# A change to a kernel

A Trainium2 kernel in Tile. Each change is traced through the code before it is run; then its result is given, and at the end why.

## The inputs

The reference program's inputs, by name, type and shape:

~~~text
x: float32 [2, 128, 256, 256]
L0_conv_W_qkv: float32 [384, 128]
L0_conv_W_out: float32 [128, 128]
L0_conv_rel_height: float32 [23, 32]
L0_conv_rel_width: float32 [23, 32]
L1_conv_w1: float32 [128, 128, 5, 1]
L1_conv_w3: float32 [128, 1, 3, 1]
L1_conv_w4: float32 [128, 3, 1, 8]
~~~

## The kernel

This version passes the check below. Parts that the changes do not touch are left out, as marked.

~~~python
from contextlib import ExitStack
import numpy as np
import concourse.bass as bass
import concourse.tile as tile
from concourse import mybir
from concourse._compat import with_exitstack
F32 = mybir.dt.float32
I32 = mybir.dt.int32
AF = mybir.ActivationFunctionType
ALU = mybir.AluOpType
AX = mybir.AxisListType
PSUM = bass.MemoryType.PSUM
DRAM = bass.MemoryType.DRAM
PE = mybir.EngineType.PE
P = 128
W = 256
HEADS = 4
DH = 32
NREL = 23
# ... lines 20 to 26 stand in the diff
    ident = np.eye(P, dtype=np.float32)
    gavg = np.zeros((P, P), np.float32)
    for g in range(P // 4):
        gavg[4 * g : 4 * g + 4, 4 * g : 4 * g + 4] = 0.25
    kb = np.zeros((HEADS, 32, 6, 10), np.float32)
    for c in range(10):
        kb[:, c, :, c] = 1.0
    for r in range(6):
        kb[:, 10 + r, r, :] = 1.0
    kb[:, 16, :, 6:] = NEG
    kb[:, 17, :, :4] = NEG
# ... lines 38 to 48 stand in the diff
    return {
        "c_ident": ident,
        "c_sel": sel.reshape(P, P),
# ... lines 52 to 58 stand in the diff
        self.nc, self.glob, self.small, self.gavg, self.ns = nc, glob, small, gavg, ns
    def new(self, name, tag):
        return self.glob.tile([P, self.ns * 4, 6], F32, tag=tag, name=name)
    def chunk(self, st, n, t):
        for c in range(t.shape[1] // 2):
            self.nc.vector.bn_stats(
                st[:, n + c, :], t[:, 2 * c : 2 * c + 2, :].rearrange("p a w -> p (a w)")
            )
    def group(self, st, ps_pool, name):
        nc, glob, small, gavg = self.nc, self.glob, self.small, self.gavg
        mv = small.tile([P, 2], F32, tag="mv", name=f"mv_{name}")
        nc.vector.bn_aggr(mv, st.rearrange("p n k -> p (n k)"))
        pm = ps_pool.tile([P, 512], F32, tag="pj", name=f"pm_{name}")
        nc.tensor.matmul(pm[:, 0:1], gavg, mv[:, 0:1], start=True, stop=True)
        mean = glob.tile([P, 1], F32, tag=f"mean_{name}", name=f"mean_{name}")
        nc.vector.tensor_copy(mean, pm[:, 0:1])
        d = small.tile([P, 1], F32, tag="d", name=f"d_{name}")
        nc.vector.tensor_sub(d, mv[:, 0:1], mean)
        q = small.tile([P, 1], F32, tag="q", name=f"q_{name}")
        nc.vector.tensor_mul(q, d, d)
        nc.vector.tensor_add(q, q, mv[:, 1:2])
        pv = ps_pool.tile([P, 512], F32, tag="pj", name=f"pv_{name}")
        nc.tensor.matmul(pv[:, 0:1], gavg, q, start=True, stop=True)
        v = small.tile([P, 1], F32, tag="v", name=f"v_{name}")
        nc.vector.tensor_scalar(v, pv[:, 0:1], 1e-5, None, ALU.add)
        sd = small.tile([P, 1], F32, tag="sd", name=f"sd_{name}")
        nc.scalar.activation(sd, v, AF.Sqrt)
        r0 = small.tile([P, 1], F32, tag="r0", name=f"r0_{name}")
        nc.vector.reciprocal(r0, sd)
        nc.vector.tensor_mul(r0, r0, v)
        nc.vector.tensor_add(r0, r0, sd)
        nc.vector.tensor_scalar(r0, r0, 0.5, None, ALU.mult)
# ... lines 91 to 97 stand in the diff
    NS = H // 8
    NU = 2 * NB * NS
    with ExitStack() as l0:
        cst = l0.enter_context(tc.tile_pool(name="f_cst", bufs=1))
        ps_pj = l0.enter_context(tc.tile_pool(name="f_pj", bufs=2, space=PSUM))
        ps_s = l0.enter_context(tc.tile_pool(name="f_s", bufs=1, space=PSUM))
        ps_o = l0.enter_context(tc.tile_pool(name="f_o", bufs=1, space=PSUM))
        def cload(name, src, shape):
            t = cst.tile(shape, F32, tag=f"f_{name}", name=f"f_{name}")
            nc.sync.dma_start(t, src)
# ... lines 108 to 116 stand in the diff
        wvT = wqkvT[:, 2 * P : 3 * P]
        xn = [cst.tile([P, 2, 2, XC, 6], F32, tag=f"f_xn{i}", name=f"f_xn{i}") for i in range(2)]
        kt = [
            [cst.tile([P, 2, XC, 6], F32, tag=f"f_kt{r}{i}", name=f"f_kt{r}{i}") for i in range(2)]
            for r in range(2)
        ]
        vt = [
# ... lines 124 to 138 stand in the diff
                norm.chunk(st_x[0], 4 * s, t)
# ... lines 140 to 146 stand in the diff
            norm.chunk(st_x[b], 2 * c, t)
        def load_rows(k):
            b, s = divmod(k, NS)
            t = rawp.tile([P, 10, W], F32, tag="raw", name=f"f_raw_{k}")
            n = min(10, H - 8 * s)
            nc.sync.dma_start(t[:, 0:n, :], x[b, :, 8 * s : 8 * s + n, :])
            raws[k] = t
        def normalise(k):
            b, s = divmod(k, NS)
            if s == 0:
                norms[b] = norm.group(st_x[b], ps_pj, f"x{b}")
                st_y[b] = norm.new(f"st_y{b}", tags[(2 * b + 2) % 3])
                if b + 1 < NB:
                    st_x[b + 1] = norm.new(f"st_x{b + 1}", tags[(2 * b + 1) % 3])
            mean, rstd = norms[b]
            cur, prev = xn[k % 2], xn[(k + 1) % 2]
            cells = cur.rearrange("p r c j i -> p (r c) j i")
            if s == 0:
                nc.gpsimd.memset(cells[:, :, :, 0:1], 0.0)
                lo = 0
            else:
# ... lines 168 to 170 left out
                lo = 1
            hi = min(10, H - 8 * s) // 2
            rows = raws[k].rearrange("p (i r) (j c) -> p c r j i", r=2, c=2)
            for c in range(2):
                nc.vector.tensor_scalar(
                    cur[:, :, c, 1:129, 1 + lo : 1 + hi], rows[:, c, :, :, lo:hi], mean, rstd,
                    ALU.subtract, ALU.mult,
                )
            if hi < 5:
                nc.gpsimd.memset(cells[:, :, :, 1 + hi : 6], 0.0)
        def keys(u):
# ... lines 182 to 285 stand in the diff
            if half == 0:
                x1s[0] = x1p.tile([P, 4, W], F32, tag="x1", name=f"f_x1_{u}")
            x1 = x1s[0]
            py = ps_pj.tile([P, 512], F32, tag="pj", name=f"f_py_{u}_{half}")
            nc.tensor.matmul(py, woT, ots.pop((u, half)), start=True, stop=True)
            for c in range(2):
                cols = slice(P * half + c, P * half + P, 2)
                nc.vector.tensor_tensor(
                    x1[:, :, cols],
                    py[:, 256 * c : 256 * c + 256].rearrange("p (m t) -> p t m", t=4),
                    raws[k][:, r:8:2, cols], ALU.add,
                )
            if half == 1:
                nc.gpsimd.dma_start(x1_d[b][s][:, r:8:2, :], x1)
# ... lines 300 to 341 stand in the diff
    NS = H // 8
    with ExitStack() as l1:
        cst = l1.enter_context(tc.tile_pool(name="f_l1c", bufs=1))
        rawp = l1.enter_context(tc.tile_pool(name="f_raw1", bufs=4))
        tp = l1.enter_context(tc.tile_pool(name="f_t1", bufs=2))
        wk = l1.enter_context(tc.tile_pool(name="f_wk1", bufs=2))
        ps_pj = l1.enter_context(tc.tile_pool(name="f_ps_pj1", bufs=1, space=PSUM))
        ps_a = l1.enter_context(tc.tile_pool(name="f_ps_a", bufs=2, space=PSUM))
        ps_g = l1.enter_context(tc.tile_pool(name="f_ps_g", bufs=1, space=PSUM))
        ps_b = l1.enter_context(tc.tile_pool(name="f_ps_b", bufs=1, space=PSUM))
        w1 = cst.tile([P, 5, P], F32, tag="w1", name="w1")
        nc.sync.dma_start(w1, io["w1T"])
        w3 = cst.tile([P, 3], F32, tag="w3", name="w3")
        nc.sync.dma_start(w3, io["w3"])
        w4 = cst.tile([P, 3, 32], F32, tag="w4", name="w4")
        nc.sync.dma_start(w4, io["w4g"])
        sel = cst.tile([P, P], F32, tag="sel", name="sel")
        nc.sync.dma_start(sel, io["c_sel"])
        xn = [cst.tile([P, 12, 260], F32, tag=f"xm{i}", name=f"xm{i}") for i in range(2)]
        for i in range(2):
            nc.gpsimd.memset(xn[i], 0.0)
        raws = {}
        def load_rows1(b, s):
            if s == 0:
                pre = rawp.tile([P, 8, W], F32, tag="raw", name=f"raw1_{b}_pre")
                nc.sync.dma_start(pre[:, 5:8, :], x1_d[b][0][:, 0:3, :])
                raws[b, -1] = pre
            t = rawp.tile([P, 8, W], F32, tag="raw", name=f"raw1_{b}_{s}")
            nc.sync.dma_start(t[:, 0:5, :], x1_d[b][s][:, 3:8, :])
            if s + 1 < NS:
                nc.sync.dma_start(t[:, 5:8, :], x1_d[b][s + 1][:, 0:3, :])
            raws[b, s] = t
        def normalise1(b, s, k, mean, rstd):
            cur, prev = xn[k % 2], xn[(k + 1) % 2]
            if s == 0:
                nc.gpsimd.memset(cur[:, 0:1, :], 0.0)
                nc.vector.tensor_scalar(
                    cur[:, 1:4, 2 : 2 + W], raws[b, -1][:, 5:8, :], mean, rstd, ALU.subtract, ALU.mult
                )
            else:
                nc.gpsimd.tensor_copy(cur[:, 0:4, :], prev[:, 8:12, :])
            n = 8 if s + 1 < NS else 5
            nc.vector.tensor_scalar(
                cur[:, 4 : 4 + n, 2 : 2 + W], raws[b, s][:, 0:n, :], mean, rstd, ALU.subtract, ALU.mult
# ... lines 386 to 388 left out
        norms = {}
# ... lines 390 to 397 left out
        for k in range(NB * NS):
            b, s = divmod(k, NS)
            xt = xn[k % 2]
            t1 = tp.tile([P, 10, W], F32, tag="t1", name=f"t1_{k}")
            if s == 0:
                nc.gpsimd.memset(t1[:, 0:1, :], 0.0)
                pa = ps_a.tile([P, 512], F32, tag="a", name=f"a_{k}_first")
# ... lines 405 to 415 left out
            for j in (2, 4, 6, 8):
                n = 1 if j == 8 and s + 1 == NS else 2
                pa = ps_a.tile([P, 512], F32, tag="a", name=f"a_{k}_{j}")
# ... lines 419 to 424 left out
            pg = ps_g.tile([P, 512], F32, tag="g", name=f"g_{k}")
            for tap in range(3):
                for j in range(4):
                    nc.tensor.matmul(
                        pg[32 * j : 32 * j + 32, :], w4[:, tap, :],
                        xt[:, 2 * j + 1 : 2 * j + 3, 2 * tap : 2 * tap + W],
                        start=tap == 0, stop=tap == 2,
                    )
            t4 = wk.tile([P, 512], F32, tag="t4", name=f"t4_{k}")
            nc.scalar.copy(t4, pg)
            t3 = wk.tile([P, 8, W], F32, tag="t3", name=f"t3_{k}")
            nc.scalar.activation(t3, t1[:, 0:8, :], AF.Copy, scale=w3[:, 0:1])
            for tap in (1, 2):
                nc.vector.scalar_tensor_tensor(
                    t3, t1[:, tap : tap + 8, :], w3[:, tap : tap + 1], t3, ALU.mult, ALU.add
                )
            y = wk.tile([P, 8, W], F32, tag="y", name=f"y_{k}")
            for j in range(4):
                pb = ps_b.tile([P, 512], F32, tag=f"b{j}", name=f"b_{k}_{j}")
# ... lines 444 to 450 left out
            nc.gpsimd.tensor_tensor(y[:, 0:3, :], y[:, 0:3, :], raws[b, s - 1][:, 5:8, :], ALU.add)
            nc.gpsimd.tensor_tensor(y[:, 3:8, :], y[:, 3:8, :], raws[b, s][:, 0:5, :], ALU.add)
            nc.gpsimd.dma_start(out[b, :, 8 * s : 8 * s + 8, :], y)
            del raws[b, s - 1]
            if k + 1 < NB * NS:
                start_strip(k + 1)
def kernel_body(tc, io, out):
    nc = tc.nc
    NB, _, H, _ = io["x"].shape
    NS = H // 8
    with ExitStack() as ctx:
        glob = ctx.enter_context(tc.tile_pool(name="f_glob", bufs=1))
        dram = ctx.enter_context(tc.tile_pool(name="f_dram", bufs=1, space=DRAM))
        small = ctx.enter_context(tc.tile_pool(name="f_small", bufs=4))
        gavg = glob.tile([P, P], F32, tag="f_gavg", name="f_gavg")
        nc.sync.dma_start(gavg, io["c_gavg"])
        x1_d = [
            [dram.tile([P, 8, W], F32, tag=f"f_x1_{b}_{s}", name=f"f_x1_{b}_{s}") for s in range(NS)]
            for b in range(NB)
        ]
# ... lines 471 to 496 stand in the diff
        nc.tensor.matmul(total[0:1, 0:1], both, ones, start=True, stop=True)
        good = glob.tile([1, 1], I32, tag="good", name="good")
        nc.vector.tensor_copy(good, total[0:1, 0:1])
    return good
@with_exitstack
def tile_halo_attention_then_conv(ctx: ExitStack, tc: tile.TileContext, io, out):
    nc = tc.nc
    x = io["x"]
    NB, _, H, _ = x.shape
    NS = H // 8
    glob = ctx.enter_context(tc.tile_pool(name="glob", bufs=1))
    dram = ctx.enter_context(tc.tile_pool(name="dram", bufs=1, space=DRAM))
    small = ctx.enter_context(tc.tile_pool(name="small", bufs=4))
    def load(name, src, shape):
        t = glob.tile(shape, F32, tag=name, name=name)
        nc.sync.dma_start(t, src)
        return t
    ident = load("ident", io["c_ident"], [P, P])
    gavg = load("gavg", io["c_gavg"], [P, P])
    x1_d = [
        [dram.tile([P, 8, W], F32, tag=f"x1_{b}_{s}", name=f"x1_{b}_{s}") for s in range(NS)]
        for b in range(NB)
    ]
    def new_stats(name, tag):
        return glob.tile([P, NS * 4, 6], F32, tag=tag, name=name)
# ... lines 522 to 524 left out
    def group_norm(st, ps_pool, name):
        mv = small.tile([P, 2], F32, tag="mv", name=f"mv_{name}")
        nc.vector.bn_aggr(mv, st.rearrange("p n k -> p (n k)"))
        pm = ps_pool.tile([P, 512], F32, tag="pj", name=f"pm_{name}")
        nc.tensor.matmul(pm[:, 0:1], gavg, mv[:, 0:1], start=True, stop=True)
        mean = glob.tile([P, 1], F32, tag=f"mean_{name}", name=f"mean_{name}")
        nc.vector.tensor_copy(mean, pm[:, 0:1])
        d = small.tile([P, 1], F32, tag="d", name=f"d_{name}")
        nc.vector.tensor_sub(d, mv[:, 0:1], mean)
        q = small.tile([P, 1], F32, tag="q", name=f"q_{name}")
        nc.vector.tensor_mul(q, d, d)
        nc.vector.tensor_add(q, q, mv[:, 1:2])
        pv = ps_pool.tile([P, 512], F32, tag="pj", name=f"pv_{name}")
        nc.tensor.matmul(pv[:, 0:1], gavg, q, start=True, stop=True)
        v = small.tile([P, 1], F32, tag="v", name=f"v_{name}")
# ... lines 540 to 550 left out
    st_x, st_y = {0: new_stats("st_x0", "st0")}, {}
    with ExitStack() as l0:
        cst = l0.enter_context(tc.tile_pool(name="l0c", bufs=1))
        ps_pj = l0.enter_context(tc.tile_pool(name="ps_pj", bufs=3, space=PSUM))
        ps_s = l0.enter_context(tc.tile_pool(name="ps_s", bufs=2, space=PSUM))
        ps_t = l0.enter_context(tc.tile_pool(name="ps_t", bufs=1, space=PSUM))
        ps_o = l0.enter_context(tc.tile_pool(name="ps_o", bufs=1, space=PSUM))
        def cload(name, src, shape):
            t = cst.tile(shape, F32, tag=name, name=name)
            nc.sync.dma_start(t, src)
            return t
# ... lines 562 to 566 left out
        wkT = wqkvT[:, P : 2 * P]
        wvT = wqkvT[:, 2 * P : 3 * P]
        wb = cst.tile([P, 4, 8, HEADS, 32], F32, tag="wb", name="wb")
        xn = [cst.tile([P, 12, XW], F32, tag=f"xn{i}", name=f"xn{i}") for i in range(2)]
        kt = [cst.tile([P, 4, 6, 130], F32, tag=f"kt{i}", name=f"kt{i}") for i in range(2)]
# ... lines 572 to 575 left out
        vt = [cst.tile([P, 4, HEADS, 33], F32, tag=f"vt{i}", name=f"vt{i}") for i in range(3)]
# ... lines 577 to 589 left out
        sp = setup.enter_context(tc.tile_pool(name="setup", bufs=1))
        wq_nat = sp.tile([P, P], F32, tag="wq_nat", name="wq_nat")
        nc.sync.dma_start(wq_nat, io["w_q"])
        relT = sp.tile([P, 2 * NREL], F32, tag="relT", name="relT")
        nc.sync.dma_start(relT, io["relT"])
        g_rel = sp.tile([P, HEADS, 2 * NREL], F32, tag="g_rel", name="g_rel")
        for h in range(HEADS):
            pg = ps_pj.tile([P, 512], F32, tag="pj", name=f"pg_{h}")
# ... lines 598 to 603 left out
        for t1 in range(4):
# ... lines 605 to 618 left out
        x1p = l0.enter_context(tc.tile_pool(name="x1", bufs=3))
        wk = l0.enter_context(tc.tile_pool(name="wk", bufs=2))
        def stats_chunk(b, c):
            t = rawp.tile([P, 4, W], F32, tag="sx", name=f"sx_{b}_{c}", bufs=2)
            nc.sync.dma_start(t, x[b, :, 4 * c : 4 * c + 4, :])
            chunk_stats(st_x[b], 2 * c, t)
        raws = {}
        def load_rows(b, s):
            if s == 0:
                pre = rawp.tile([P, 2, W], F32, tag="pre", name=f"raw_{b}_pre", bufs=1)
                nc.sync.dma_start(pre, x[b, :, 0:2, :])
                raws[b, -1] = pre
            t = rawp.tile([P, 8, W], F32, tag="raw", name=f"raw_{b}_{s}")
            n = min(8, H - 8 * s - 2)
            nc.sync.dma_start(t[:, 0:n, :], x[b, :, 8 * s + 2 : 8 * s + 2 + n, :])
            raws[b, s] = t
        def normalise(b, s, k, mean, rstd):
            cur, prev = xn[k % 2], xn[(k + 1) % 2]
            if s == 0:
                nc.gpsimd.memset(cur[:, 0:2, :], 0.0)
                nc.vector.tensor_scalar(
                    cur[:, 2:4, 2 : 2 + W], raws[b, -1], mean, rstd, ALU.subtract, ALU.mult
                )
            else:
                nc.gpsimd.tensor_copy(cur[:, 0:4, 0:260], prev[:, 8:12, 0:260])
            n = min(8, H - 8 * s - 2)
            nc.vector.tensor_scalar(
                cur[:, 4 : 4 + n, 2 : 2 + W], raws[b, s][:, 0:n, :], mean, rstd, ALU.subtract, ALU.mult
            )
            if n < 8:
                nc.gpsimd.memset(cur[:, 4 + n : 12, :], 0.0)
        def keys(b, s, k):
            cur, prev = kt[k % 2], kt[(k + 1) % 2]
            xt = xn[k % 2]
            if s > 0:
                nc.gpsimd.tensor_copy(cur[:, :, 0:2, :], prev[:, :, 4:6, :])
            for ab in range(4):
                r, c = ab // 2, ab % 2
                for lo, hi in ((0, 2), (2, 6)) if s == 0 else ((2, 6),):
                    n = hi - lo
                    pk = ps_pj.tile([P, 512], F32, tag="pj", name=f"pk_{k}_{ab}_{lo}")
                    nc.tensor.matmul(
                        pk[:, : n * P], wkT, xt[:, 2 * lo + r : 2 * hi : 2, 2 + c : 2 + W : 2],
                        start=True, stop=True,
                    )
                    nc.scalar.copy(
                        cur[:, ab, lo:hi, 1:129], pk[:, : n * P].rearrange("p (r c) -> p r c", c=P)
                    )
# ... lines 667 to 671 left out
        def biases(k):
            xv = xn[k % 2].rearrange("p r (k c) -> p r c k", c=16)
            for t1 in range(4):
                pa = ps_pj.tile([P, 512], F32, tag="pj", name=f"pa_{k}_{t1}")
                for v in range(8):
                    col = 2 + 8 * (v // 4) + 2 * (v % 4)
                    c, k0 = col % 16, col // 16
                    nc.tensor.matmul(
                        pa[:, 64 * v : 64 * v + 64],
                        wb[:, t1, v].rearrange("p h r -> p (h r)"),
                        xv[:, 2 + 2 * t1 : 4 + 2 * t1, c : c + 2, k0 : k0 + NPAIR],
                        start=True, stop=True,
                    )
                for h in range(HEADS):
                    nc.scalar.copy(
                        abd[32 * h : 32 * h + 16, :, :, h, t1, :].rearrange("p k n v -> p (k n) v"),
                        pa[32 * h : 32 * h + 16, :].rearrange("p (v m) -> p m v", v=8),
                    )
        def queries(k, ab):
            r, c = ab // 2, ab % 2
            pq = ps_pj.tile([P, 512], F32, tag="pj", name=f"pq_{k}_{ab}")
            nc.tensor.matmul(
                pq, wq_s, xn[k % 2][:, 2 + r : 10 : 2, 2 + c : 2 + W : 2], start=True, stop=True
            )
            for h in range(HEADS):
                nc.scalar.copy(
                    qbd[ab % 2][32 * h : 32 * h + 32, :, h].rearrange("p n t v -> p t n v"),
                    pq[32 * h : 32 * h + 32, :].rearrange("p (t n v) -> p t n v", t=4, v=8),
                )
        def values(i):
            k, g = divmod(i, 8)
            ab, half = divmod(g, 2)
            pv = ps_pj.tile([P, 512], F32, tag="pj", name=f"pv_{i}")
            for j in range(8):
                r0 = 64 * (j % 2)
                nc.tensor.matmul(
                    pv[r0 : r0 + 60, P * (j // 2) : P * (j // 2) + P],
                    xu[ab % 2][:, 8 * half + j].rearrange("p r c -> p (r c)"), wvT, start=True, stop=True,
                )
            for r0 in (0, 64):
                (nc.vector.tensor_copy if r0 else nc.scalar.copy)(
                    vt[i % 3][r0 : r0 + 60, :, :, 0:32],
                    pv[r0 : r0 + 60, :].rearrange("p (j h d) -> p j h d", j=4, h=HEADS),
                )
        def scores(i):
            k, g = divmod(i, 8)
            ab, half = divmod(g, 2)
            ps = ps_s.tile([P, 8, 64], F32, tag="s", name=f"s_{i}")
            for j in range(8):
                c0 = 8 * (8 * half + j)
                dst = ps[:, j, 0:60]
                nc.tensor.matmul(
                    dst, qbd[ab % 2][:, 8 * half + j].rearrange("p h t v -> p (h t v)"),
                    kt[k % 2][:, ab, :, c0 : c0 + 10], start=True, stop=False,
                )
                nc.tensor.matmul(
                    dst, abd[:, ab, 8 * half + j].rearrange("p h t v -> p (h t v)"), kb,
                    start=False, stop=True,
                )
            mx = wk.tile([P, 8, 1], F32, tag="mx", name=f"mx_{i}")
            nc.vector.tensor_reduce(mx, ps[:, :, 0:60], AX.X, ALU.max)
            p = pt[i % 3]
            nc.vector.tensor_tensor(p[:, :, 0:60], ps[:, :, 0:60], mx.to_broadcast([P, 8, 60]), ALU.subtract)
            nc.scalar.activation(p[:, :, 0:60], p[:, :, 0:60], AF.Exp)
        pts = {}
# ... lines 737 to 747 left out
        po = {}
        def attend(i):
            half = i % 2
            if half == 0:
                for par in range(2):
                    po[par] = ps_o.tile([P, 8, 33], F32, tag=f"o{par}", name=f"o_{i}_{par}")
            t = pts.pop(i)
            v = vt[i % 3]
            for j in range(4):
                for par in range(2):
                    r0 = 64 * par
                    for h in range(HEADS):
                        nc.tensor.matmul(
                            po[par][32 * h : 32 * h + 32, 4 * half + j, :],
                            t[r0 : r0 + 60, j, 32 * h : 32 * h + 32],
                            v[r0 : r0 + 60, j, h, :],
                            start=True, stop=True,
                        )
        ots = {}
        def head_outputs(i):
            on = wk.tile([P, 8, 2, 32], F32, tag="on", name=f"on_{i}", bufs=1)
            for par in range(2):
                rc = wk.tile([P, 8, 1], F32, tag="rc", name=f"rc_{i}_{par}")
                nc.vector.reciprocal(rc, po[par][:, :, 32:33])
                nc.vector.tensor_tensor(
                    on[:, :, par, :], po[par][:, :, 0:32], rc.to_broadcast([P, 8, 32]), ALU.mult
                )
            ot = wk.tile([P, 512], F32, tag="ot", name=f"ot_{i}")
            nc.vector.transpose(ot, on.rearrange("p a b d -> p (a b d)"))
            ots[i] = ot
        x1s = {}
# ... lines 779 to 786 left out
            py = ps_pj.tile([P, 512], F32, tag="pj", name=f"py_{i}")
# ... lines 788 to 801 left out
        norms = {}
# ... lines 803 to 811 left out
        last = NB * NS * 8
# ... lines 813 to 842 left out
    with ExitStack() as l1:
        cst = l1.enter_context(tc.tile_pool(name="l1c", bufs=1))
        rawp = l1.enter_context(tc.tile_pool(name="raw1", bufs=4))
        tp = l1.enter_context(tc.tile_pool(name="t1", bufs=2))
        wk = l1.enter_context(tc.tile_pool(name="wk1", bufs=2))
        ps_pj = l1.enter_context(tc.tile_pool(name="ps_pj1", bufs=1, space=PSUM))
        ps_a = l1.enter_context(tc.tile_pool(name="ps_a", bufs=3, space=PSUM))
# ... lines 850 to 856 left out
        xn = [cst.tile([P, 12, 260], F32, tag=f"xm{i}", name=f"xm{i}") for i in range(2)]
        for i in range(2):
            nc.gpsimd.memset(xn[i], 0.0)
        raws = {}
# ... lines 861 to 870 left out
        def normalise1(b, s, k, mean, rstd):
            cur, prev = xn[k % 2], xn[(k + 1) % 2]
# ... lines 873 to 885 left out
        norms = {}
# ... lines 887 to 894 left out
        for k in range(NB * NS):
            b, s = divmod(k, NS)
            xt = xn[k % 2]
            t1 = tp.tile([P, 10, W], F32, tag="t1", name=f"t1_{k}")
            if s == 0:
                nc.gpsimd.memset(t1[:, 0:1, :], 0.0)
                pa = ps_a.tile([P, 512], F32, tag="a", name=f"a_{k}_first")
# ... lines 902 to 906 left out
                nc.scalar.copy(t1[:, 1, :], pa[:, 0:W])
            else:
                nc.gpsimd.tensor_copy(t1[:, 0:2, :], t1s[k - 1][:, 8:10, :])
            t1s[k] = t1
            if s + 1 == NS:
                nc.gpsimd.memset(t1[:, 9:10, :], 0.0)
            for j in (2, 4, 6, 8):
                n = 1 if j == 8 and s + 1 == NS else 2
                pa = ps_a.tile([P, 512], F32, tag="a", name=f"a_{k}_{j}")
                for tap in range(5):
                    nc.tensor.matmul(
                        pa[:, : n * W], w1[:, tap, :], xt[:, j - 2 + tap : j - 2 + tap + n, 2 : 2 + W],
                        start=tap == 0, stop=tap == 4,
                    )
                nc.scalar.copy(t1[:, j : j + n, :].rearrange("p r w -> p (r w)"), pa[:, : n * W])
            t3 = wk.tile([P, 8, W], F32, tag="t3", name=f"t3_{k}")
            nc.scalar.activation(t3, t1[:, 0:8, :], AF.Copy, scale=w3[:, 0:1])
            for tap in (1, 2):
                nc.vector.scalar_tensor_tensor(
                    t3, t1[:, tap : tap + 8, :], w3[:, tap : tap + 1], t3, ALU.mult, ALU.add
                )
            y = wk.tile([P, 8, W], F32, tag="y", name=f"y_{k}")
            for j in range(0, 8, 2):
                pb = ps_b.tile([P, 512], F32, tag="b", name=f"b_{k}_{j}")
                for tap in range(3):
                    nc.tensor.matmul(
                        pb, w4[:, tap, :], xt[:, j + 1 : j + 3, 2 * tap : 2 * tap + W],
# ... lines 934 to 938 left out
                )
            nc.gpsimd.tensor_tensor(y[:, 0:3, :], y[:, 0:3, :], raws[b, s - 1][:, 5:8, :], ALU.add)
            nc.gpsimd.tensor_tensor(y[:, 3:8, :], y[:, 3:8, :], raws[b, s][:, 0:5, :], ALU.add)
            nc.gpsimd.dma_start(out[b, :, 8 * s : 8 * s + 8, :], y)
            del raws[b, s - 1]
            if k + 1 < NB * NS:
                start_strip(k + 1)
def lay_out(inputs):
    c = np.ascontiguousarray
    w_qkv = np.asarray(inputs["L0_conv_W_qkv"])
# ... lines 949 to 963 stand in the diff
        "w_qkvT": c(w_qkv.T),
# ... lines 965 to 972 stand in the diff
        "w4g": c(np.pad(w4, ((0, 0), (0, 0), (0, 32 - w4.shape[-1])))),
        **host_constants(),
    }
def kernel(**inputs):
    import concourse.bacc as bacc
    from concourse.bass_utils import run_bass_kernel_spmd
    arrays = lay_out(inputs)
    nc = bacc.Bacc("TRN2", target_bir_lowering=False, num_devices=1)
    io = {
# ... lines 982 to 985 left out
    with tile.TileContext(nc) as tc:
        kernel_body(tc, io, out)
    r = run_bass_kernel_spmd(nc, [{f"in_{n}": a for n, a in arrays.items()}], core_ids=[0])
    return r.results[0]["out"]
~~~

## The check

Each version is built for the chip and then run in the instruction-level simulator with its race detector on. The run must end, and the outputs must be finite and agree with the reference within bounds. A version can fail by a data race, a semaphore race, a deadlock, NaN or inf, wrong values, a read of memory that it has not written, or a refusal by the build. The simulator fills memory that was never written with NaN and refuses most reads of bytes that still belong to an earlier tile. Tile gives a tile its slot at its first write; tiles of one tag take their slots in the order in which the code first writes them, while other ready work may be reordered; a deadlock over slots is found when the kernel is built.

## Change 1, to the kernel above

~~~diff
--- before.py
+++ after.py
@@ -20,7 +20,7 @@
 SCALE = DH ** -0.5
 NEG = -1.0e30
 NPAIR = 16
-XC = 130
+XC = 131
 XW = 272
 DEN_LOW, DEN_HIGH = 1.0e-24, 1.0e36
 def host_constants():
@@ -38,11 +38,22 @@
     flag = np.zeros((2, 4 * NPAIR * 4, 2, 4), np.float32)
     flag[0, :, 0] = 1.0
     flag[1, :, 1] = 1.0
-    mask = np.full((2, 64, 2), NEG, np.float32)
-    for key in range(60):
-        c = key // 6
-        mask[:, key, 0] = 0.0 if c < 6 else NEG
-        mask[:, key, 1] = 0.0 if c >= 4 else NEG
+    hot = np.zeros((HEADS, 32, 64), np.float32)
+    for key in range(64):
+        j, i = divmod(key, 6)
+        if key < 60:
+            if j < 6:
+                hot[:, j, key] = 1.0
+            if j >= 4:
+                hot[:, 6 + j - 4, key] = 1.0
+            hot[:, 12 + i, key] = 1.0
+        hot[:, 18, key] = 0.0 if j < 6 else NEG
+        hot[:, 19, key] = 0.0 if 4 <= j < 10 else NEG
+    keep = np.zeros((HEADS, 32, 2, 2), np.float32)
+    for e in range(2):
+        keep[:, 6 * e : 6 * e + 6, e, 0] = 1.0
+        keep[:, 12:18, e, 0] = 1.0
+        keep[:, 18 + e, e, 1] = 1.0
     sel = np.zeros((4, 32, P), np.float32)
     for ch in range(P):
         sel[:, ch % 8, ch] = 1.0
@@ -52,7 +63,8 @@
         "c_gavg": gavg,
         "c_kb": kb.reshape(P, 60),
         "c_flag": flag.reshape(2, 4 * NPAIR, 32),
-        "c_mask": mask.reshape(P, 2),
+        "c_hot": hot.reshape(P, 64),
+        "c_keep": keep.reshape(P, 4),
     }
 class Norms:
     def __init__(self, nc, glob, small, gavg, ns):
@@ -91,7 +103,7 @@
         rstd = glob.tile([P, 1], F32, tag=f"rstd_{name}", name=f"rstd_{name}")
         nc.vector.reciprocal(rstd, r0)
         return mean, rstd
-def attention_fast(tc, io, x1_d, norm, st_x, st_y, tags, rc_all):
+def attention_fast(tc, io, x1_d, norm, st_x, st_y, tags, ends):
     nc = tc.nc
     x = io["x"]
     NB, _, H, _ = x.shape
@@ -108,9 +120,8 @@
             return t
         wqkvT = cload("wqkvT", io["w_qkvT"], [P, 3 * P])
         woT = cload("woT", io["w_outT"], [P, P])
-        mask = cload("mask", io["c_mask"], [P, 2])
-        rw = cload("rw", io["rw"], [P, 8, 60])
-        rh = cload("rh", io["rh"], [P, 4, 60])
+        hot = cload("hot", io["c_hot"], [P, 64])
+        keep = cload("keep", io["c_keep"], [P, 4])
         wq_s = cst.tile([P, P], F32, tag="f_wq_s", name="f_wq_s")
         nc.scalar.mul(wq_s, wqkvT[:, 0:P], SCALE)
         wkT = wqkvT[:, P : 2 * P]
@@ -124,15 +135,36 @@
             cst.tile([P, NPAIR, HEADS, 33], F32, tag=f"f_vt{i}", name=f"f_vt{i}") for i in range(2)
         ]
         sc = [ps_s.tile([P, 512], F32, tag=f"s{h}", name=f"f_s{h}") for h in range(HEADS)]
+        wb = cst.tile([P, 4, 4, HEADS, 32], F32, tag="f_wb", name="f_wb")
         for i in range(2):
             nc.gpsimd.memset(xn[i], 0.0)
             for r in range(2):
                 nc.gpsimd.memset(kt[r][i], 0.0)
             nc.gpsimd.memset(vt[i], 1.0)
-        for h in range(HEADS):
-            nc.vector.memset(sc[h], 0.0)
+        nc.gpsimd.memset(wb, 0.0)
         with ExitStack() as setup:
             sp = setup.enter_context(tc.tile_pool(name="f_setup", bufs=6))
+            wq_nat = sp.tile([P, P], F32, tag="wq_nat", name="f_wq_nat", bufs=1)
+            nc.sync.dma_start(wq_nat, io["w_q"])
+            relT = sp.tile([P, 2 * NREL], F32, tag="relT", name="f_relT", bufs=1)
+            nc.sync.dma_start(relT, io["relT"])
+            g_rel = sp.tile([P, HEADS, 2 * NREL], F32, tag="g_rel", name="f_g_rel", bufs=1)
+            for h in range(HEADS):
+                pg = ps_pj.tile([P, 512], F32, tag="pj", name=f"f_pg_{h}")
+                nc.tensor.matmul(
+                    pg[:, : 2 * NREL], wq_nat[32 * h : 32 * h + 32, :],
+                    relT[32 * h : 32 * h + 32, :], start=True, stop=True,
+                )
+                nc.scalar.mul(g_rel[:, h, :], pg[:, : 2 * NREL], SCALE)
+            for t in range(4):
+                o = 11 - 2 * t
+                nc.scalar.copy(wb[:, t, 0, :, 0:6], g_rel[:, :, o : o + 11 : 2])
+                nc.scalar.copy(wb[:, t, 0, :, 6:12], g_rel[:, :, o : o + 11 : 2])
+                for t1 in range(1, 4):
+                    nc.scalar.copy(wb[:, t, t1, :, 0:12], wb[:, t, 0, :, 0:12])
+                o = NREL + 11 - 2 * t
+                for t2 in range(4):
+                    nc.scalar.copy(wb[:, t2, t, :, 12:18], g_rel[:, :, o : o + 11 : 2])
             for s in range(NS):
                 t = sp.tile([P, 8, W], F32, tag="sx", name=f"f_sx_0_{s}")
                 nc.sync.dma_start(t, x[0, :, 8 * s : 8 * s + 8, :])
@@ -140,7 +172,7 @@
         rawp = l0.enter_context(tc.tile_pool(name="f_raw", bufs=4))
         x1p = l0.enter_context(tc.tile_pool(name="f_x1", bufs=2))
         wk = l0.enter_context(tc.tile_pool(name="f_wk", bufs=2))
-        raws, norms, qs, pts, ots, x1s, po = {}, {}, {}, {}, {}, {}, {}
+        raws, norms, qs, cfs, pts, ots, x1s, pos, rcs = ({} for _ in range(9))
         def stats_chunk(b, c):
             t = rawp.tile([P, 4, W], F32, tag="sx", name=f"f_sx_{b}_{c}", bufs=2)
             nc.sync.dma_start(t, x[b, :, 4 * c : 4 * c + 4, :])
@@ -182,104 +214,129 @@
             k, r = divmod(u, 2)
             s = k % NS
             cur, prev, xt = kt[r][k % 2], kt[r][(k + 1) % 2], xn[k % 2]
+            def part(c, lo, hi):
+                n = hi - lo
+                pk = ps_pj.tile([P, 512], F32, tag="pj", name=f"f_pk_{u}_{c}_{lo}")
+                nc.tensor.matmul(
+                    pk[:, : n * P], wkT, xt[:, r, c, 1:129, lo:hi], start=True, stop=True
+                )
+                nc.scalar.copy(
+                    cur[:, c, 1:129, lo:hi], pk[:, : n * P].rearrange("p (j i) -> p j i", i=n)
+                )
             if s > 0:
                 nc.gpsimd.tensor_copy(cur[:, :, :, 0:2], prev[:, :, :, 4:6])
-            for c in range(2):
-                for lo, hi in ((0, 2), (2, 6)) if s == 0 else ((2, 6),):
-                    n = hi - lo
-                    pk = ps_pj.tile([P, 512], F32, tag="pj", name=f"f_pk_{u}_{c}_{lo}")
-                    nc.tensor.matmul(
-                        pk[:, : n * P], wkT, xt[:, r, c, 1:129, lo:hi], start=True, stop=True
-                    )
-                    nc.scalar.copy(
-                        cur[:, c, 1:129, lo:hi], pk[:, : n * P].rearrange("p (j i) -> p j i", i=n)
-                    )
+            parts = [(c, 0, 2) for c in range(2)] if s == 0 else []
+            return [lambda p=p: part(*p) for p in parts + [(c, 2, 6) for c in range(2)]]
         def queries(u):
             k, r = divmod(u, 2)
             q = wk.tile([P, 2, 512], F32, tag="q", name=f"f_q_{u}")
             qs[u] = q
-            for c in range(2):
+            def part(c):
                 pq = ps_pj.tile([P, 512], F32, tag="pj", name=f"f_pq_{u}_{c}")
                 nc.tensor.matmul(
                     pq, wq_s, xn[k % 2][:, r, c, 1:129, 1:5], start=True, stop=True
                 )
                 nc.scalar.copy(q[:, c, :], pq)
-        def values(u):
+            return [lambda c=c: part(c) for c in range(2)]
+        def coefficients(k, t2):
+            if t2 == 0:
+                cfs[k] = wk.tile([P, 2, 2, 512], F32, tag="cf", name=f"f_cf_{k}")
+            cf = cfs[k].rearrange("p r c (n e b t) -> p e b t (r c n)", e=2, b=4, t=4)
+            pa = ps_pj.tile([P, 512], F32, tag="pj", name=f"f_pa_{k}_{t2}")
+            def part(t1):
+                nc.tensor.matmul(
+                    pa[:, P * t1 : P * t1 + P], wb[:, t2, t1].rearrange("p h x -> p (h x)"),
+                    xn[k % 2][:, :, :, 1 + t2 : 129 : 4, 1 + t1], start=True, stop=True,
+                )
+                if t1 == 3:
+                    for e in range(2):
+                        nc.scalar.activation(
+                            cf[:, e, t2], pa.rearrange("p (t m e) -> p e t m", t=4, e=2)[:, e],
+                            AF.Identity, bias=keep[:, 2 * e + 1 : 2 * e + 2],
+                            scale=keep[:, 2 * e : 2 * e + 1],
+                        )
+            return [lambda t=t: part(t) for t in range(4)]
+        def values(u, j):
             k, r = divmod(u, 2)
-            xt = xn[k % 2]
-            for j in range(4):
-                pv = ps_pj.tile([P, 512], F32, tag="pj", name=f"f_pv_{u}_{j}")
-                for n in range(4):
+            xt = xn[k % 2].rearrange("p r c j i -> p r c (j i)")
+            pv = ps_pj.tile([P, 512], F32, tag="pj", name=f"f_pv_{u}_{j}")
+            def part(n):
+                for c in range(2):
+                    o = 48 * (4 * j + n)
+                    nc.tensor.matmul(
+                        pv[64 * c : 64 * c + 64, P * n : P * n + P], xt[:, r, c, o : o + 64], wvT,
+                        start=True, stop=True,
+                    )
+                if n == 3:
+                    nc.scalar.copy(
+                        vt[u % 2][:, 4 * j : 4 * j + 4, :, 0:32],
+                        pv.rearrange("p (n h d) -> p n h d", n=4, h=HEADS),
+                    )
+            return [lambda n=n: part(n) for n in range(4)]
+        def biases(u):
+            k, r = divmod(u, 2)
+            for h in range(HEADS):
+                rows = slice(32 * h, 32 * h + 32)
+                for c in range(2):
+                    nc.tensor.matmul(
+                        sc[h][64 * c : 64 * c + 64, :], hot[rows, :], cfs[k][rows, r, c, :],
+                        start=True, stop=False, skip_group_check=True,
+                    )
+        def scores(u, g):
+            k, r = divmod(u, 2)
+            heads = (2 * g, 2 * g + 1)
+            keys_k = kt[r][k % 2].rearrange("p c j i -> p c (j i)")
+            def part(n):
+                for h in heads:
+                    rows = slice(32 * h, 32 * h + 32)
                     for c in range(2):
-                        col = 8 * (4 * j + n)
                         nc.tensor.matmul(
-                            pv[64 * c : 64 * c + 60, P * n : P * n + P],
-                            xt[:, r, c, col : col + 10].rearrange("p j i -> p (j i)"), wvT, start=True, stop=True,
+                            sc[h][64 * c : 64 * c + 64, 32 * n : 32 * n + 32],
+                            keys_k[rows, c, 48 * n : 48 * n + 64], qs[u][rows, c, 32 * n : 32 * n + 32],
+                            start=False, stop=n == NPAIR - 1, skip_group_check=True,
                         )
-                for c in range(2):
-                    (nc.scalar.copy if c and j > 1 else nc.vector.tensor_copy)(
-                        vt[u % 2][64 * c : 64 * c + 60, 4 * j : 4 * j + 4, :, 0:32],
-                        pv[64 * c : 64 * c + 60].rearrange("p (n h d) -> p n h d", n=4, h=HEADS),
-                    )
-        def scores(u):
-            k, r = divmod(u, 2)
-            q = qs.pop(u).rearrange("p c (n v t) -> p c n v t", n=NPAIR, v=8)
-            lanes = [(h, c) for h in range(HEADS) for c in range(2)]
-            def lane(h, c):
-                return (
-                    sc[h][64 * c : 64 * c + 60].rearrange("p (n v t) -> p n v t", n=NPAIR, v=8),
-                    q[32 * h : 32 * h + 32, c],
-                    slice(32 * h, 32 * h + 32),
-                )
-            def mm(out, w, m, start, stop):
-                nc.tensor.matmul(out, w, m, start=start, stop=stop, skip_group_check=True)
-            for v in range(8):
-                for h, c in lanes:
-                    o, m, rows = lane(h, c)
-                    mm(o[:, :, v], rw[rows, v, :], m[:, :, v], v == 0, False)
-            for t in range(4):
-                for h, c in lanes:
-                    o, m, rows = lane(h, c)
-                    mm(o[:, :, :, t], rh[rows, t, :], m[:, :, :, t], False, False)
-            for n in range(NPAIR):
-                for h, c in lanes:
-                    o, m, rows = lane(h, c)
-                    keys_n = kt[r][k % 2][rows, c, 8 * n : 8 * n + 10].rearrange("p j i -> p (j i)")
-                    mm(o[:, n], keys_n, m[:, n], False, n == NPAIR - 1)
-        def numerators(u):
-            p = wk.tile([P, HEADS, 512], F32, tag="p", name=f"f_p_{u}")
-            pts[u] = p
-            for h in range(HEADS):
-                for e in range(2):
-                    nc.scalar.activation(
-                        p[:, h].rearrange("p (n e q) -> p n e q", e=2, q=16)[:, :, e],
-                        sc[h].rearrange("p (n e q) -> p n e q", e=2, q=16)[:, :, e],
-                        AF.Exp, bias=mask[:, e : e + 1],
-                    )
+                if n == NPAIR - 1:
+                    if g == 0:
+                        pts[u] = wk.tile([P, HEADS, 512], F32, tag="p", name=f"f_p_{u}")
+                    for h in heads:
+                        nc.scalar.activation(pts[u][:, h], sc[h], AF.Exp)
+            return [lambda n=n: part(n) for n in range(NPAIR)]
         def attend(u, half):
-            for c in range(2):
-                po[c] = ps_o.tile([P, 8, 33], F32, tag=f"o{c}", name=f"f_o_{u}_{half}_{c}")
             p, v = pts[u], vt[u % 2]
-            for n in range(8):
+            po = [
+                ps_o.tile([P, 8, 33], F32, tag=f"o{c}", name=f"f_o_{u}_{half}_{c}")
+                for c in range(2)
+            ]
+            def part(n):
                 m = 8 * half + n
                 for c in range(2):
-                    rows = slice(64 * c, 64 * c + 60)
+                    rows = slice(64 * c, 64 * c + 64)
                     for h in range(HEADS):
                         nc.tensor.matmul(
                             po[c][32 * h : 32 * h + 32, n, :], p[rows, h, 32 * m : 32 * m + 32],
                             v[rows, m, h, :], start=True, stop=True,
                         )
-        def head_outputs(u, half):
+                if n == 7:
+                    head_outputs(u, half, po)
+            return [lambda n=n: part(n) for n in range(8)]
+        def head_outputs(u, half, po):
+            k, r = divmod(u, 2)
+            if (r, half) == (0, 0):
+                rcs[0] = wk.tile([P, 8, 8, 1], F32, tag="rc", name=f"f_rc_{k}")
             on = wk.tile([P, 2, 8, 32], F32, tag="on", name=f"f_on_{u}_{half}")
             for c in range(2):
-                rc = rc_all[:, 2 * (2 * u + half) + c]
+                rc = rcs[0][:, 4 * r + 2 * half + c]
                 nc.vector.reciprocal(rc, po[c][:, :, 32:33])
                 nc.vector.tensor_tensor(
                     on[:, c], po[c][:, :, 0:32], rc.to_broadcast([P, 8, 32]), ALU.mult
                 )
-            ot = wk.tile([P, 512], F32, tag=f"ot{half}", name=f"f_ot_{u}_{half}")
+            ot = wk.tile([P, 512], F32, tag=f"ot{half}", name=f"f_ot_{u}_{half}", bufs=1)
             nc.vector.transpose(ot, on.rearrange("p c n d -> p (c n d)"))
             ots[u, half] = ot
+            if (r, half) == (1, 1):
+                flat = rcs[0].rearrange("p a b c -> p (a b c)")
+                nc.vector.tensor_reduce(ends[:, 0, k : k + 1], flat, AX.X, ALU.max)
+                nc.vector.tensor_reduce(ends[:, 1, k : k + 1], flat, AX.X, ALU.min)
         def project(u, half):
             k, r = divmod(u, 2)
             b, s = divmod(k, NS)
@@ -300,42 +357,54 @@
                 norm.chunk(st_y[b], 4 * s + 2 * r, x1)
                 if r == 1:
                     del raws[k]
+        def merge(small, large):
+            done = 0
+            for i, f in enumerate(small):
+                f()
+                upto = (i + 1) * len(large) // len(small)
+                for g in large[done:upto]:
+                    g()
+                done = upto
+            for g in large[done:]:
+                g()
         load_rows(0)
         load_rows(1)
         with tc.manual_schedule(engines={PE}):
             normalise(0)
-            keys(0)
-            queries(0)
-            values(0)
-            for u in range(NU + 1):
+            merge(keys(0) + queries(0), [])
+            for t2 in range(4):
+                merge(coefficients(0, t2), [])
+            for u in range(NU + 2):
                 k, r = divmod(u, 2)
                 b, s = divmod(k, NS)
-                if u < NU:
-                    if r == 0:
-                        if k + 2 < NB * NS:
-                            load_rows(k + 2)
-                        if k + 1 < NB * NS:
-                            normalise(k + 1)
-                    scores(u)
-                    numerators(u)
-                    if b + 1 < NB and s + 1 < NS:
-                        stats_chunk(b + 1, 2 * s + r)
-                        if u < 2:
-                            stats_chunk(b + 1, 2 * NS - 2 + u)
-                if u + 1 < NU:
-                    values(u + 1)
-                if u > 0:
-                    project(u - 1, 0)
-                    project(u - 1, 1)
-                if u < NU:
-                    attend(u, 0)
-                    head_outputs(u, 0)
-                    if u + 1 < NU:
-                        queries(u + 1)
-                        keys(u + 1)
-                    attend(u, 1)
-                    head_outputs(u, 1)
-                    del pts[u]
+                now, last = u < NU, 0 < u <= NU
+                more = now and k + 1 < NB * NS
+                if now and r == 0:
+                    if k + 2 < NB * NS:
+                        load_rows(k + 2)
+                    if more:
+                        normalise(k + 1)
+                if now and b + 1 < NB and s + 1 < NS:
+                    stats_chunk(b + 1, 2 * s + r)
+                    if u < 2:
+                        stats_chunk(b + 1, 2 * NS - 2 + u)
+                if now:
+                    biases(u)
+                    merge(scores(u, 0), values(u, 0) + (queries(u + 1) if u + 1 < NU else []))
+                merge(
+                    attend(u - 1, 0) if last else [],
+                    ([lambda: project(u - 2, 1)] if u > 1 else []) + (values(u, 1) if now else [])
+                    + (coefficients(k + 1, 2 * r) if more else []),
+                )
+                if now:
+                    merge(scores(u, 1), values(u, 2) + (keys(u + 1) if u + 1 < NU else []))
+                    del qs[u]
+                merge(
+                    attend(u - 1, 1) if last else [],
+                    ([lambda: project(u - 1, 0)] if last else []) + (values(u, 3) if now else [])
+                    + (coefficients(k + 1, 2 * r + 1) if more else []),
+                )
+                pts.pop(u - 1, None)
 def convolutions_fast(tc, io, x1_d, norm, st_y, out):
     nc = tc.nc
     NB, _, H, _ = io["x"].shape
@@ -471,26 +540,25 @@
         norm = Norms(nc, glob, small, gavg, NS)
         tags = ("f_st0", "f_st1", "f_st2")
         st_x, st_y = {0: norm.new("f_st_x0", tags[0])}, {}
-        rc_all = glob.tile([P, 8 * NB * NS, 8, 1], F32, tag="rc_all", name="rc_all")
-        attention_fast(tc, io, x1_d, norm, st_x, st_y, tags, rc_all)
-        good = in_range(tc, glob, rc_all)
+        ends = glob.tile([P, 2, NB * NS], F32, tag="f_ends", name="f_ends")
+        attention_fast(tc, io, x1_d, norm, st_x, st_y, tags, ends)
+        good = in_range(tc, glob, ends)
         convolutions_fast(tc, io, x1_d, norm, st_y, out)
         count = nc.values_load(good, min_val=0, max_val=P)
     with tc.If(count < P):
         tile_halo_attention_then_conv(tc, io, out)
-def in_range(tc, glob, rc_all):
+def in_range(tc, glob, ends):
     nc = tc.nc
     with ExitStack() as ctx:
         sp = ctx.enter_context(tc.tile_pool(name="f_range", bufs=1))
         ps = ctx.enter_context(tc.tile_pool(name="f_range_ps", bufs=1, space=PSUM))
-        flat = rc_all.rearrange("p a b c -> p (a b c)")
-        ends = sp.tile([P, 2], F32, tag="ends", name="ends")
-        nc.vector.tensor_reduce(ends[:, 0:1], flat, AX.X, ALU.max)
-        nc.vector.tensor_reduce(ends[:, 1:2], flat, AX.X, ALU.min)
-        nc.vector.tensor_scalar(ends[:, 0:1], ends[:, 0:1], 1.0 / DEN_LOW, None, ALU.is_le)
-        nc.vector.tensor_scalar(ends[:, 1:2], ends[:, 1:2], 1.0 / DEN_HIGH, None, ALU.is_ge)
+        span = sp.tile([P, 2], F32, tag="span", name="span")
+        nc.vector.tensor_reduce(span[:, 0:1], ends[:, 0, :], AX.X, ALU.max)
+        nc.vector.tensor_reduce(span[:, 1:2], ends[:, 1, :], AX.X, ALU.min)
+        nc.vector.tensor_scalar(span[:, 0:1], span[:, 0:1], 1.0 / DEN_LOW, None, ALU.is_le)
+        nc.vector.tensor_scalar(span[:, 1:2], span[:, 1:2], 1.0 / DEN_HIGH, None, ALU.is_ge)
         both = sp.tile([P, 1], F32, tag="both", name="both")
-        nc.vector.tensor_mul(both, ends[:, 0:1], ends[:, 1:2])
+        nc.vector.tensor_mul(both, span[:, 0:1], span[:, 1:2])
         ones = sp.tile([P, 1], F32, tag="ones", name="ones")
         nc.vector.memset(ones, 1.0)
         total = ps.tile([P, 512], F32, tag="total", name="total")
@@ -949,15 +1017,6 @@
     rel = np.concatenate(
         [np.asarray(inputs["L0_conv_rel_width"]).T, np.asarray(inputs["L0_conv_rel_height"]).T], axis=1
     )
-    rw = np.zeros((DH, 8, 10, 6), np.float32)
-    rh = np.zeros((DH, 4, 10, 6), np.float32)
-    for v in range(8):
-        for j in range(10):
-            if 0 <= 11 + 2 * (j - v) < NREL:
-                rw[:, v, j, :] = rel[:, 11 + 2 * (j - v)][:, None]
-    for t1 in range(4):
-        for j in range(6):
-            rh[:, t1, :, j] = rel[:, NREL + 11 + 2 * (j - t1)][:, None]
     w4 = np.asarray(inputs["L1_conv_w4"])[:, :, 0, :]
     return {
         "x": c(np.asarray(inputs["x"])),
@@ -965,8 +1024,6 @@
         "w_q": c(w_qkv[:P]),
         "w_outT": c(np.asarray(inputs["L0_conv_W_out"]).T),
         "relT": c(np.tile(rel, (HEADS, 1))),
-        "rw": c(np.tile(rw.reshape(1, DH, 8, 60), (HEADS, 1, 1, 1)).reshape(P, 8, 60)),
-        "rh": c(np.tile(rh.reshape(1, DH, 4, 60), (HEADS, 1, 1, 1)).reshape(P, 4, 60)),
         "w1T": c(np.asarray(inputs["L1_conv_w1"])[:, :, :, 0].transpose(1, 2, 0)),
         "w3": c(np.asarray(inputs["L1_conv_w3"])[:, 0, :, 0]),
         "w4": c(np.tile(w4, (1, 1, P // w4.shape[-1]))),
~~~

### Trace

1. Hunks in order.
   - `XC` 130→131: shapes of `xn` and `kt`.
   - Host: `c_mask` gives way to `c_hot` [P,64] and `c_keep` [P,4].
   - `attention_fast` takes `ends`. The loads of `rw`, `rh` and `mask` go.
   - New `wb` [P,4,4,4,32]. The memset of `sc` goes. Setup builds `g_rel` through `pj` tiles.
   - `keys`, `queries`, `coefficients`, `values`, `scores` and `attend` return part lists. Tags: `cf`, `q`, `p`, `rc`, `on`, `ot0`/`ot1` (bufs=1), `pj`, `o0`/`o1`.
   - `merge` and a loop of `NU + 2` trips: `attend` runs one trip late, `project` one or two.
   - `in_range` reads `ends`. `lay_out` drops `rw` and `rh`.

2. Host names. `cload("hot", io["c_hot"], ...)` and `c_keep` are returned by `host_constants`. `w_q` and `relT` remain in `lay_out`. No printed line still reads `rw`, `rh` or `c_mask`; lines 562 to 566 are left out.

3. Bounds with 64 keys. `xn` and `kt` rows hold 131*6 = 786 elements. For n=15 the slice is 720:784, inside. Elements 780 to 783 are column 130, rows 0 to 3. Are those written? `nc.gpsimd.memset(xn[i], 0.0)` and the `kt` memset cover whole tiles, and normalisation writes columns 1 to 128. For n<15, keys 60 to 63 are real cells of the next column, finite.

4. Do keys 60 to 63 leak into the softmax? For key=60, j=10: `hot[:, 18]` is NEG since j<6 fails, and `hot[:, 19]` is NEG since `4 <= j < 10` fails. The e=0 queries need row 18 equal to 1, the e=1 queries row 19. `keep[:, 18 + e, e, 1] = 1.0` is flat column 2e+1, used as bias, and its scale is 0 there. So cf = 0*pa+1 = 1 on the right row and 0 on the other. The score is near -1e30 and Exp gives 0. 0 times a finite `vt` row adds nothing.

5. Width bias. The old table held rel[11+2(j-v)], with v = 4e+b.
   - The new `wb[:, t, 0, :, 0:6]` is `g_rel[o + 2x]`, o = 11-2t, t = t2 = b. For e=0, x=j gives 11+2(j-b), correct.
   - For e=1, rows 6 to 11 with x = j-4 give 11+2(j-4-b), correct.
   - Columns 4 and 5 have both hot rows set; `keep` zeroes the unwanted set.

6. Height bias. `wb[:, t2, t, :, 12:18]` starts at NREL+11-2t and `hot[:, 12+i]` selects i: rel[NREL+11+2(i-t1)], as before. The largest index is 34+10=44, below 46. `g_rel` carries SCALE, as `wq_s` did. wq_nat rows 32h contract with relT rows 32h, both on 32 partitions.

7. Coefficient layout. The moving operand takes columns `1 + t2 : 129 : 4`, 32 of them, in 2x2x32 = 128 elements, matching `pa[:, P*t1 : P*t1+P]`. Column 4m+t2 with m = 2n+e is query column n*8+4e+t2, so b=t2. In `cf`, r, c, n have steps 1024, 512, 32; with n=16 they fold into one step of 32, count 64. Source `[:, e]` is [P,4,64] and the destination is [P,4,64]. A `[P,1]` scale and bias are allowed on ScalarE, which may read PSUM.

8. Removed memset of `sc`: who writes those bytes first? `biases(u)` writes `sc[h][64c:64c+64, :]`, 512 columns, `start=True`. Both c cover 128 partitions. Does c=1's start clear c=0's bits? The Trainium skill's PSUM page puts the zero region at bank x written quadrants: 0-1 against 2-3, disjoint. `scores` then uses `start=False` on columns 32n, where the bits are set. Exp reads only written bytes.

9. Row tiles sharing a bank. The PSUM page warns that different row tiles writing one bank collide. In `biases` and `scores`, head h goes only to `sc[h]`. In `attend`, row tile 64c goes only to `po[c]`. Setup's `pg` for h=0 and h=2 may share a slot, but `nc.scalar.mul(g_rel...)` reads the first before reuse. `values`, `coefficients` and `project` use K=128. Banks: 2+4+2 = 8.

10. `pj` slots under PE program order. In a merge, `values` and `coefficients` call `tile()` before `project` does, yet `project` writes first. Could that hold a slot? Slots come at first write, and the `large` list runs one tile's parts wholly before the next. Small parts (`scores`, `attend`) use other tags. Each tile's reader follows its last part, so two slots suffice.

11. First trips. Before the loop: keys(0), queries(0), coefficients(0, 0..3). At u=0: biases(0), scores(0,0) with values(0,0) and queries(1), values(0,1) and coefficients(1,0), scores(0,1) with values(0,2) and keys(1), values(0,3) and coefficients(1,1). At u=1 attend(0,·) finds all four quarters of `vt[0]`, and coefficients(1,2) and (1,3) finish before biases(2).

12. Lifetimes in a middle trip u=2k.
   - `cf` for k+1 reuses k-1's slot, last read by biases(2k-1).
   - `p`: u and u-1 live, two slots.
   - `q`: u and u+1 live; u-1 is done.
   - `raw`: load k+2 while k-1 waits for project(2k-1,1) at trip 2k+1. Live k-1 to k+2: four slots, exactly `bufs=4`.
   - `vt[u%2]` is written after attend(u-2).
   - `ot0` is written in the first attend merge and read by project(u-1,0) in the second. `ot1` is written at the second's end and read next trip. One slot each is enough.
   - `x1` of u-1 starts after x1 of u-2 closes in the same trip.

13. Last trips. u=NU runs attend(NU-1), project(NU-2,1) and project(NU-1,0). u=NU+1 has `now` and `last` false and runs only project(NU-1,1). `merge([], large)` runs everything. `pts.pop(u - 1, None)` is safe at u=0. Each lambda using u runs within its own trip.

14. `kt` and `xn`. keys(u+1) writes the other r or the other parity than scores(u,1) reads. normalise(k+1) overwrites k-1's `xn`, whose last reader, values(2k-1,3), is earlier and tracked.

15. `rc` and `ends`. Index `4*r + 2*half + c` fills 0 to 7 before the (1,1) reductions. Every k writes both `ends` columns, so `in_range` reads no unwritten bytes, and its thresholds are unchanged.

16. Space in the l0 scope. `xn` 25152, `kt` 25152, `vt` 16896, `wb` 8192, weights and constants about 2830: 78 KB. `wk`: q 8192, cf 16384, p 16384, rc 512, on 4096, ot 4096 = 49664. `raw` and `sx` 49152, `x1` 8192. The sum is near 185 KB, with about 11 KB for `glob` at H=256. The usable limit is about 212992 bytes, so roughly 15 KB stay free.

17. Weighing. No fault emerged. The riskiest access is the Exp over all 128 partitions of `sc[h]` without the memset, closed by `hot[rows, :]` being 64 columns wide with `start=True` over 512 columns. Remaining doubt lies in the builder's handling of the `(r c n)` rearrange and of tiles requested before earlier-written ones. The forecast is a pass.

Verdict before the run: it passes the check (chance of passing: 83 in 100).

### Result

The version passed the check.

## Why change 1 passed

A near version failed with a data race:

~~~text
PsumBankConflict: PSUM bank conflict (core 0): PE WRITE(f_s00_161) and the earlier PE WRITE(f_s00_161) both use PSUM bank 2, partitions 0-31, and nothing orders them: the earlier instruction is PE instruction #45 and engine PE is only synchronized with PE instructions through #28. PSUM collision: two Tensor Engine matmuls from different row tiles (stationary operands at SBUF partitions 0 and 32, tiling mode 32x64) write the same PSUM bank quadrant (partitions 0-63 and 0-63) without ordering. The PE array runs different row tiles of one tiling mode concurrently; on trn2 this is NRT error 1004 (PSUM_COLLISION) at 4 or more fp32 columns per matmul and silently wrong sums at 1-2 columns.
[cut]
~~~

From that version to this one (the hunks that bear on the fault; 3 others are left out):

~~~diff
--- before.py
+++ after.py
@@ -135,8 +135,5 @@
             cst.tile([P, NPAIR, HEADS, 33], F32, tag=f"f_vt{i}", name=f"f_vt{i}") for i in range(2)
         ]
-        sc = [
-            [ps_s.tile([P, 2, 256], F32, tag=f"s{f}{g}", name=f"f_s{f}{g}") for g in range(2)]
-            for f in range(2)
-        ]
+        sc = [ps_s.tile([P, 512], F32, tag=f"s{h}", name=f"f_s{h}") for h in range(HEADS)]
         wb = cst.tile([P, 4, 4, HEADS, 32], F32, tag="f_wb", name="f_wb")
         for i in range(2):
@@ -277,33 +274,34 @@
                     )
             return [lambda n=n: part(n) for n in range(4)]
-        lanes = [(h, c) for h in range(HEADS) for c in range(2)]
-        def scores(u, half):
+        def biases(u):
             k, r = divmod(u, 2)
-            def biases():
-                for h, c in lanes:
+            for h in range(HEADS):
+                rows = slice(32 * h, 32 * h + 32)
+                for c in range(2):
+                    nc.tensor.matmul(
+                        sc[h][64 * c : 64 * c + 64, :], hot[rows, :], cfs[k][rows, r, c, :],
+                        start=True, stop=False, skip_group_check=True,
+                    )
+        def scores(u, g):
+            k, r = divmod(u, 2)
+            heads = (2 * g, 2 * g + 1)
+            keys_k = kt[r][k % 2].rearrange("p c j i -> p c (j i)")
+            def part(n):
+                for h in heads:
                     rows = slice(32 * h, 32 * h + 32)
-                    nc.tensor.matmul(
-                        sc[half][h // 2][64 * c : 64 * c + 64, h % 2], hot[rows, :],
-                        cfs[k][rows, r, c, 256 * half : 256 * half + 256],
-                        start=h % 2 == 0, stop=False, skip_group_check=True,
-                    )
-            def part(n):
-                m = 8 * half + n
-                for h, c in lanes:
-                    rows = slice(32 * h, 32 * h + 32)
-                    nc.tensor.matmul(
-                        sc[half][h // 2][64 * c : 64 * c + 64, h % 2, 32 * n : 32 * n + 32],
-                        kt[r][k % 2].rearrange("p c j i -> p c (j i)")[rows, c, 48 * m : 48 * m + 64],
-                        qs[u][rows, c, 32 * m : 32 * m + 32],
-                        start=False, stop=n == 7, skip_group_check=True,
-                    )
-                if n == 7:
-                    p = wk.tile([P, HEADS, 256], F32, tag=f"p{half}", name=f"f_p_{u}_{half}")
-                    pts[u, half] = p
-                    for g in range(2):
-                        nc.scalar.activation(p[:, 2 * g : 2 * g + 2, :], sc[half][g], AF.Exp)
-            return [biases] + [lambda n=n: part(n) for n in range(8)]
+                    for c in range(2):
+                        nc.tensor.matmul(
+                            sc[h][64 * c : 64 * c + 64, 32 * n : 32 * n + 32],
+                            keys_k[rows, c, 48 * n : 48 * n + 64], qs[u][rows, c, 32 * n : 32 * n + 32],
+                            start=False, stop=n == NPAIR - 1, skip_group_check=True,
+                        )
+                if n == NPAIR - 1:
+                    if g == 0:
+                        pts[u] = wk.tile([P, HEADS, 512], F32, tag="p", name=f"f_p_{u}")
+                    for h in heads:
+                        nc.scalar.activation(pts[u][:, h], sc[h], AF.Exp)
+            return [lambda n=n: part(n) for n in range(NPAIR)]
         def attend(u, half):
-            p, v = pts.pop((u, half)), vt[u % 2]
+            p, v = pts[u], vt[u % 2]
             po = [
                 ps_o.tile([P, 8, 33], F32, tag=f"o{c}", name=f"f_o_{u}_{half}_{c}")
~~~

The easiest place to break is the score accumulation. Each head contracts on its own 32 rows (`rows = slice(32 * h, 32 * h + 32)`), so each head is a separate PE row tile. The line that keeps this right is `sc = [ps_s.tile([P, 512], ...tag=f"s{h}"...) for h in range(HEADS)]`: `biases` and `scores` write head h only to `sc[h]`, one bank per row tile. The two `c` halves in a bank use the same row tile and disjoint quadrants (0-63 and 64-127).

The near version wrote `sc[half][h // 2][64 * c : 64 * c + 64, h % 2]`, so heads 0 and 1 shared bank f_s00. Its message names that: two writes of `f_s00_161`, stationary operands at partitions 0 and 32, both on partitions 0-63, unordered. Those are heads 0 and 1 with c=0; likely the near version's `biases` matmuls, since the message does not say which loop. Disjoint columns did not help.

The rule is in the message and in the Trainium skill's PSUM page: different row tiles of one tiling mode may not write one bank and quadrant at the same time, and software must order them.

`attend` keeps the same rule: row tile `64 * c` goes only to `po[c]`. Dropping the `sc` memset is safe because `biases` writes all 512 columns of all 128 partitions with `start=True`.

The trace in hindsight. The forecast was right. Step 9 decided it: head h "goes only to `sc[h]`", which is what the near version lacked, and row tile 64c only to `po[c]`. Step 8 supports it by closing the removed memset. Recounting gives 784 against 786 elements, eight PSUM banks, four live `raw` slots, and 185232 bytes in the l0 scope. The `glob` figure in step 16 rests on H=256. Step 17 ranked the Exp read as riskiest, while the near run shows bank sharing was the sharper risk. The pass settles the doubts about the `(r c n)` rearrange and about tiles requested before ones written earlier, for the build and the simulator; a chip run is not run.

To carry over. When matmuls that contract on different 32-row slices are regrouped, list for each PSUM bank and quadrant which stationary start partitions write it. Disjoint columns do not separate two row tiles, but a bank for each row tile does.
